# A change to a kernel

A Trainium2 kernel in raw Bass. Each change is traced through the code before it is run; then its result is given, and at the end why.

## The inputs

From the reference program:

~~~python
kernel_name = 'mk_decoder_preln_d1_seqx_r8_d90bc3'
~~~

The reference program's inputs, by name, type and shape:

~~~text
x: float32 [64, 64, 128]
ctx_1024: float32 [64, 64, 128]
L0_attn_W_DQ: float32 [128, 32]
L0_attn_b_DQ: float32 [32]
L0_attn_W_UQ: float32 [32, 1024]
L0_attn_b_UQ: float32 [1024]
L0_attn_W_DKV: float32 [128, 32]
L0_attn_b_DKV: float32 [32]
L0_attn_W_UK: float32 [32, 1024]
L0_attn_b_UK: float32 [1024]
L0_attn_W_UV: float32 [32, 1024]
L0_attn_b_UV: float32 [1024]
L0_attn_W_QR: float32 [32, 256]
L0_attn_b_QR: float32 [256]
L0_attn_W_KR: float32 [128, 32]
L0_attn_b_KR: float32 [32]
L0_attn_W_O: float32 [1024, 128]
L0_attn_b_O: float32 [128]
L0_xattn_Wg: float32 [128, 8]
L0_xattn_bg: float32 [8]
L0_xattn_W1: float32 [8, 128, 512]
L0_xattn_b1: float32 [8, 512]
L0_xattn_W2: float32 [8, 512, 128]
L0_xattn_b2: float32 [8, 128]
L0_ffn_gate_w: float32 [32, 128]
L0_ffn_gate_bias: float32 [32]
L0_ffn_w_gate: float32 [32, 64, 128]
L0_ffn_w_up: float32 [32, 64, 128]
L0_ffn_w_down: float32 [32, 128, 64]
L0_ffn_sh_gate: float32 [128, 128]
L0_ffn_sh_up: float32 [128, 128]
L0_ffn_sh_down: float32 [128, 128]
~~~

## The kernel

This version passes the check below. Parts that the changes do not touch are left out, as marked.

~~~python
import math
from contextlib import ExitStack
import concourse.bass as bass
from concourse import mybir
F32 = mybir.dt.float32
F32R = mybir.dt.float32r
U32 = mybir.dt.uint32
I32 = mybir.dt.int32
ALU = mybir.AluOpType
ACT = mybir.ActivationFunctionType
AX = mybir.AxisListType
ds = bass.ds
P = 128
T, D = 4096, 128
NT = T // P
ST = 512
NS = T // ST
TPS = ST // P
S = 64
SPT = P // S
H, DK, DC, DR = 8, 128, 32, 32
QR = DC + 1
KV = DC + DR
HP = H // 2
KR = S + QR
# ... lines 26 to 30 left out
E2, I2 = 32, 64
NP2 = E2 // 2
NC2 = NP2 + 1
GR, GE, TOPG = 8, 4, 4
NG = NC2 // 4 * 3 + 1
NP = 6
FB2 = (0, 1, 4, 5)
# ... lines 38 to 52 stand in the diff
SM_SCALE = 1.0 / math.sqrt(DK + DR)
HUGE = 1e30
LAG1, NB1, RB1, WB, XB, BB = 4, 6, 4, 3, 3, 6
LAG2, RB2, CB2, TB2 = 3, 4, 10, 6
BEHIND, EARLY = 5, 5
SC = 4
BG = 2
# ... lines 60 to 64 left out
def steps_at(i, p):
    steps = [(name, 1) for name, s in FIRST.items() if divmod(s, NC2) == (i, p)]
    return steps + [(name, j) for name, s in SLOTS.items() if name not in ("accS", "tp", "x2")
                    for j in [i + 1 if s >= 0 else i + 2] if s % NC2 == p and 2 <= j < NS]
def weighted_at():
    steps, done = {}, 0
    for n in range(NS * NC2):
        left = NS * NC2 - 1 - n
        last = max(1, done, n + 1 - min(BEHIND, left))
        steps[n], done = range(done, last), last
    assert done == NS * NC2
# ... lines 76 to 87 left out
def decoder_kernel(nc, x, ctx_in, W_DQ, b_DQ, W_UQ, b_UQ, W_DKV, b_DKV, W_UK, b_UK, W_UV, b_UV, W_QR, b_QR,
                   W_KR, b_KR, W_O, b_O, Wg, bg, W1, b1, W2, b2, gate_w, gate_bias, w_gate, w_up, w_down,
# ... lines 90 to 97 left out
    xs = nc.dram_tensor("x_sorted", (NBK * ST, D), F32, kind="Internal").ap()
    ys = nc.dram_tensor("y_sorted", (NBK * ST, D), F32, kind="Internal").ap()
    cs = nc.dram_tensor("c_rows", (NS, E2, ST), F32, kind="Internal").ap()
    xs_v, ys_v = (z.rearrange("(b p t) d -> b p t d", p=P, t=TPS) for z in (xs, ys))
    with ExitStack() as stack:
# ... lines 103 to 105 left out
        bank = [stack.enter_context(nc.psum_tensor(f"bank{i}", [P, 512], F32)) for i in range(4)]
# ... lines 107 to 110 left out
        x_all = sb("x_all", [P, NT, D])
# ... lines 112 to 115 left out
        before = sb("before", [P, GR, GR])
# ... lines 117 to 128 left out
        with ExitStack() as outer:
# ... lines 130 to 132 left out
            Nov = sb("Nov", [P, 2, D])
            obz, obb = (sb(n, [P, D]) for n in ("obz", "obb"))
# ... lines 135 to 137 left out
            bkv = sb("bkv", [2 * KV, 1])
# ... lines 139 to 157 left out
            ctxb = a("ctxb", [P, NS, TPS, P])
            cxT = a("cxT", [P, 2, 2, ST])
            lgT = a("lgT", [P, NQ, 2 * P])
            wq_a, wk_a, wv_a = (a(n, [QR, H, DK]) for n in ("wq_a", "wk_a", "wv_a"))
            wqr_a = a("wqr_a", [QR, H, DR])
            wo_a = a("wo_a", [P, H, D])
            hq = a("hq", [P, H, S])
            hk = a("hk", [P, H, DC])
            hkb = a("hkb", [P, H, 1])
            hv = a("hv", [P, H, DC])
            hvb = a("hvb", [P, H, DC])
            wdq_f, wkv_f = a("wdq_f", [P, KR]), a("wkv_f", [P, 2 * KV])
            b1f = a("b1f", [NC1, P])
            gwf = a("gwf", [E2, D])
            bo_row = a("bo_row", [1, D])
# ... lines 173 to 176 left out
            b2r = a("b2r", [E1, D])
            xn = a("xn", [P, 2, TPS, D])
            xnh, xnl = (a(n, [P, ST], F32R) for n in ("xnh", "xnl"))
            cq = a("cq", [KR, 2, ST])
            kvS = a("kvS", [2 * KV, 2, ST], F32R)
            ckvD = a("ckvD", [DC, 2, TPS * SPT, 2, S])
            kst = a("kst", [KR, 2, HP, ST])
            smax, ssum, rden = (a(n, [P, NP, H, 1]) for n in ("smax", "ssum", "rden"))
            sm = a("sm", [P, NP, H * S])
            ph = a("ph", [P, H * S])
# ... lines 187 to 189 left out
            xsb = a("xsb", [P, SC, D])
        late = stack.enter_context(ExitStack())
        bcb = allocator(late)("bcb", [P, NP2, ST])
        with ExitStack() as st:
            a = allocator(st)
            W1h, W1l, W2h, W2l = (a(n, [P, 2, F1], F32R) for n in ("W1h", "W1l", "W2h", "W2l"))
            xg = a("xg", [P, XB, TPS, D])
            xh, xl = (a(n, [P, 2, ST], F32R) for n in ("xh", "xl"))
# ... lines 198 to 200 left out
            ysb = a("ysb", [P, 2, TPS, D])
        with ExitStack() as st:
# ... lines 203 to 206 left out
            yg = a("yg", [P, 2, TPS, 2, D])
# ... lines 208 to 217 left out
            xnp = a("xnp", [P, TPS, D])
# ... lines 219 to 233 left out
        s_rope, s_bias, s_wo = (sem(n) for n in ("rope_in", "head_biases_in", "wo_in"))
        s_xin = [sem(f"x_in{i}") for i in range(3)]
# ... lines 236 to 250 left out
        s_shift, s_exp1 = sem("router1_shifted"), sem("router1_exp")
        s_picked, s_rank, s_pos, s_eb = (
            sem(n) for n in ("router1_picked", "router1_ranks", "router1_positions", "block_experts"))
        s_rows, s_rowsS = sem("rows_spread"), sem("rows_read")
        s_hps, s_hqk, s_hv = (sem(n) for n in ("heads_transposed", "hq_and_hk", "hv"))
        s_gps, s_G, s_ops, s_N = (sem(n) for n in ("absorbed", "absorbed_read", "out_products", "out_products_read"))
# ... lines 257 to 263 stand in the diff
        F = {n: sem("f2_" + n) for n in (
            "up gate act rc t dn accS tp x2 cmb1 cmb bst pstat prstd pnb pxn pxT_ps fxh xT fxl lg lgS back sc cw c_ps cT "
            "chain").split()}
        s_cs = sem("c_rows_out")
        s_bc = [sem(f"c_broadcast{g}") for g in range(4)]
        s_out = sem("out_done")
# ... lines 270 to 286 left out
        def _(sp):
            def load_x(part):
                t = (slice(0, 8), slice(8, 16), slice(16, NT))[part]
                sp.dma_start(x_all[:, t, :], x_v[:, t, :]).then_inc(s_xin[part], 16)
            def load_ctx(i):
                sp.dma_start(ctxb[:, i, :, :], ctx_v[:, i * TPS:(i + 1) * TPS, :]).then_inc(s_ctx[i // 2], 16)
            for dst, w in ((wq_a, W_UQ), (wk_a, W_UK), (wv_a, W_UV)):
                sp.dma_start(dst[0:DC, :, :], w.rearrange("c (h k) -> c h k", h=H)).then_inc(s_heads, 16)
            load_x(0)
            sp.dma_start(wqr_a[0:DC, :, :], W_QR.rearrange("c (h r) -> c h r", h=H)).then_inc(s_rope, 16)
            sp.dma_start(wqr_a[DC:QR, :, :], b_QR.rearrange("(o h r) -> o h r", o=1, h=H)).then_inc(s_rope, 16)
# ... lines 298 to 311 stand in the diff
                         wraw[:, WB - 1, 0, :].unsqueeze(1).to_broadcast([P, NBK, F1])).then_inc(s_zero, 16)
            sp.wait_ge(s_eb, 1)
            def load_raw(g):
                if g == NG - 1:
                    for n, sh in enumerate((sh_gate, sh_up, sh_down)):
                        sp.dma_start(f2_raw(g)[:, n, :], sh).then_inc(s_late, 16)
# ... lines 318 to 323 left out
                sp.dma_start(dst, src).then_inc(s_late, 16)
            def load_expert(b):
                if b == WB - 1:
                    sp.wait_ge(s_zero, 16)
                if b >= WB:
                    sp.wait_ge(B["w1l"], b - WB + 1)
                    sp.wait_ge(B["w2l"], b - WB + 1)
                if b >= BB:
                    sp.wait_ge(B["yT"], b - BB + 1)
                e = sp.value_load(ebi[0:1, b:b + 1], min_val=0, max_val=E1 - 1)
                sp.dma_start(wraw[:, b % WB, 0, :].unsqueeze(1),
                             W1[ds(e, 1), :, :].rearrange("e d f -> d e f")).then_inc(s_w[b % WB], 16)
                sp.dma_start(wraw[:, b % WB, 1, :].rearrange("p (c d) -> p c d", c=FB).unsqueeze(1),
                             W2[ds(e, 1), :, :].rearrange("e (c p) d -> p e c d", p=P)).then_inc(s_w[b % WB], 16)
                sp.dma_start(bcur[:, b % BB, :].unsqueeze(1), bT[:, ds(e, 1), :]).then_inc(s_w[b % WB], 16)
            def load_sorted(b):
                if b >= XB:
                    sp.wait_ge(B["xT_ps"], b - XB + 1)
                sp.dma_start(xg[:, b % XB, :, :], xs_v[b]).then_inc(s_xg[b % XB], 16)
            def store_sorted(b):
                sp.wait_ge(B["ysb"], b + 1)
                sp.dma_start(ys_v[b], ysb[:, b % 2, :, :]).then_inc(s_y[b % 2], 16)
            for b in range(WB):
                load_expert(b)
            for i in range(SC):
                sp.wait_ge(s_sc[i], NT // SC * 32)
# ... lines 350 to 362 left out
            def store_out(i):
                sp.wait_ge(F["x2"], i + 1)
                sp.dma_start(out_v[:, i * TPS:(i + 1) * TPS, :], x_all[:, i * TPS:(i + 1) * TPS, :]).then_inc(s_out, 16)
            def spread_c(j):
                sp.wait_ge(F["cT"], j + 1)
                for t in range(TPS):
                    sp.dma_start(cs[j][:, t * P:(t + 1) * P], cT[t * E2:(t + 1) * E2, :]).then_inc(s_cs, 16)
                sp.wait_ge(s_cs, 16 * TPS * (j + 1))
                rows = cs[j].rearrange("(k q) t -> q k t", q=2)
                for g in range(NBG):
                    at = slice(g * BG, (g + 1) * BG)
                    if j >= 1:
                        sp.wait_ge(F["t"], (j - 1) * NC2 + g * BG + 12)
                    before_it = j * NBG // 4 + g // 4
                    if before_it >= 1:
                        sp.wait_ge(s_bc[g % 4], 32 * before_it)
                    for q in range(2):
                        sp.dma_start(bcb[q * I2:(q + 1) * I2, at, :],
                                     rows[q:q + 1, at, :].to_broadcast([I2, BG, ST])).then_inc(s_bc[g % 4], 16)
            spread_c(0)
            for j in range(1, NS):
# ... lines 384 to 386 left out
            store_out(NS - 2)
            store_out(NS - 1)
            sp.wait_ge(s_out, 16 * NS)
        @block.gpsimd
        def _(pool):
            ch = Chain(pool, s_pchain)
            def split(high, low, src):
                ch.done(pool.tensor_scalar(high, src, 1.0, 0.0, ALU.mult, ALU.add))
# ... lines 395 to 404 left out
            biases = [(bkv[r * KV:r * KV + DC, :], col(b_DKV)) for r in range(2)]
            biases += [(bkv[r * KV + DC:(r + 1) * KV, :], col(b_KR)) for r in range(2)]
# ... lines 407 to 409 left out
            def rstd1(part):
                pool.wait_ge(s_stat, part + 1)
                t = slice(*PARTS[part])
                pool.tensor_tensor(mv1[:, t, 1], mv1[:, t, 1], mhalf[:, t], ALU.pow).then_inc(s_pow, 1)
            rstd1(0)
            rstd1(1)
# ... lines 416 to 419 left out
            rstd1(2)
# ... lines 421 to 437 left out
            def normalise_p(n):
                pool.wait_ge(A["rden"], n + 1)
                at = sm[:, n % NP, :].rearrange("p (h t) -> p h t", h=H)
                pool.tensor_tensor(at, at, rden[:, n % NP, :, :].to_broadcast([P, H, S]), ALU.mult)\
# ... lines 442 to 454 left out
            def router1_positions():
                pool.wait_ge(s_cnt, 1)
                pool.wait_ge(s_base, 1)
                ch.done(pool.tensor_tensor(pa[:, :, :], pa[:, :, :], nbase[:, :].unsqueeze(2).to_broadcast([P, E1, NT]),
                                           ALU.add))
                for c, chosen in enumerate((pick, pick2)):
                    ch.done(pool.tensor_tensor(chosen[:, :, :], pa[:, :, :].rearrange("p e t -> p t e"),
                                               chosen[:, :, :], ALU.mult))
                    ch.done(pool.tensor_tensor(fold[:, :, :], chosen[:, :, 0:4], chosen[:, :, 4:8], ALU.add))
# ... lines 464 to 481 stand in the diff
            def w_high(b, part):
                if part == 0:
                    pool.wait_ge(s_w[b % WB], 48 * (b // WB + 1))
                if part == 0 and b >= 2:
                    pool.wait_ge(B["up"], FB * (b - 1))
                if part == 1 and b >= 2:
                    pool.wait_ge(B["dn"], FB * (b - 1))
                pool.tensor_scalar((W1h, W2h)[part][:, b % 2, :], wraw[:, b % WB, part, :], 1.0, 0.0, ALU.mult,
                                   ALU.add).then_inc(B[("w1h", "w2h")[part]], 1)
# ... lines 491 to 495 left out
            for n in range(NCB):
# ... lines 497 to 506 left out
                pool.tensor_scalar(h1h[:, n % NB1, :], r1[:, n % RB1, :], 1.0, 0.0, ALU.mult, ALU.add)\
# ... lines 508 to 518 left out
            def rstd(j):
                pool.wait_ge(F["pstat"], j + 1)
                pool.tensor_tensor(mvp[:, :, 1], mvp[:, :, 1], meps[:, :], ALU.add).then_inc(F["prstd"], 1)
# ... lines 522 to 530 left out
            for i in range(NS):
                for p in range(NC2):
# ... lines 533 to 535 left out
                    if i + 2 < NS and p % 2 == 0 and p < 8:
                        gather(i + 2, p // 2)
        @block.scalar
        def _(act):
            def copy(dst, src):
                return act.activation(dst, src, ACT.Copy)
            for dst, b in ((wq_a, b_UQ), (wk_a, b_UK), (wv_a, b_UV)):
                act.dma_start(dst[DC:QR, :, :], b.rearrange("(o h k) -> o h k", o=1, h=H)).then_inc(s_heads, 16)
            wkv_v = wkv_f[:, :].rearrange("p (r k) -> p r k", r=2)
            for dst, src in ((wdq_f[:, 0:DC], W_DQ), (wdq_f[:, S:S + DC], W_DQ),
                             (wkv_v[:, :, 0:DC], W_DKV.unsqueeze(1).to_broadcast([P, 2, DC])),
                             (wkv_v[:, :, DC:KV], W_KR.unsqueeze(1).to_broadcast([P, 2, DR]))):
# ... lines 548 to 550 left out
            heads = [bank[3 + n][:, 0:H * QR].rearrange("p (h c) -> p h c", h=H) for n in range(3)]
# ... lines 552 to 563 left out
            def spread_rows():
# ... lines 565 to 568 left out
                copy(bT[:, :, FB:FB + 1], bank[0][:, 192:192 + E1].unsqueeze(2))
# ... lines 570 to 573 left out
            def out_absorbed():
                act.wait_ge(s_ops, 1)
                copy(Nov[:, :, :], bank[5][:, 0:2 * D].rearrange("p (k d) -> p k d", k=2))
                copy(obz[:, :], bank[5][:, 2 * D:3 * D]).then_inc(s_N, 1)
            def out_bias():
                act.wait_ge(s_ops, 2)
                copy(obb[:, :], bank[0][:, 3 * D:4 * D]).then_inc(s_N, 1)
            def normalise1(m, t):
                if m >= 2 and t == 0:
                    act.wait_ge(A["xT"], m - 1)
                at = m * TPS + t
                for part, (first, _) in enumerate(PARTS):
                    if at == first:
                        act.wait_ge(s_rstd1, part + 1)
                ins = act.activation(xn[:, m % 2, t, :], x_all[:, at, :], ACT.Identity, bias=nm1[:, at:at + 1],
                                     scale=mv1[:, at, 1:2])
                if t == TPS - 1:
                    ins.then_inc(A["xn"], 1)
            def head(name, m, part):
                q = m % 2
                if name == "xn":
                    normalise1(m, part)
                if name == "xh":
                    act.wait_ge(A["xT"], m + 1)
                    if m >= 1:
                        act.wait_ge(A["cq_ps"], m)
                    copy(xnh[:, :], bank[1][:, :]).then_inc(A["xh"], 1)
                if name == "kvS":
# ... lines 602 to 608 stand in the diff
                if name == "cqS":
                    act.wait_ge(A["cq_ps"], m + 1)
                    if m >= 2:
                        act.wait_ge(A["s_ps"], (m - 1) * TPS)
                    act.activation(cq[:, q, :], bank[3][0:KR, :], ACT.Identity, bias=bq[:, :]).then_inc(A["cq"], 1)
                if name == "kst":
                    act.wait_ge(A["k_ps"], m * HP + part + 1)
                    if m >= 2 and part == 0:
                        act.wait_ge(A["s_ps"], (m - 1) * TPS)
                    act.activation(kst[:, q, part, :], bank[2 + part % 2][0:KR, :], ACT.Identity,
                                   bias=kb[0:KR, part:part + 1]).then_inc(A["kst"], 1)
                if name == "vh":
                    act.wait_ge(A["v_ps"], m + 1)
                    if m == 0:
                        act.wait_ge(s_vzero, 1)
                    if m >= 2:
                        act.wait_ge(A["u_ps"], (m - 1) * TPS)
                    vp = bank[1][:, 0:TPS * SPT * DC].rearrange("p (b c) -> p b c", c=DC)
                    for j in range(2):
                        at = slice(j * S, (j + 1) * S)
                        ins = copy(vf[at, q, :, j, :], vp[at, :, :])
                    ins.then_inc(A["vh"], 1)
            def exponent(n):
                act.wait_ge(A["sm"], n + 1)
                at = sm[:, n % NP, :]
                act.activation(at, at, ACT.Exp, scale=SM_SCALE).then_inc(A["exp"], 1)
            def transposed_p(n):
                act.wait_ge(A["pT_ps"], n + 1)
                if n >= 1:
                    act.wait_ge(A["u_ps"], n)
                copy(ph[:, :], bank[6][:, :]).then_inc(A["ph"], 1)
# ... lines 640 to 644 left out
            for n in range(-LEAD, NT + TAIL):
                if n == -8:
                    absorbed()
                for step in head_steps(n, ("vh", "kst", "kvS", "cqS", "xh", "xn")):
                    head(*step)
# ... lines 650 to 661 left out
                if 0 <= n - LAG["exp"] < NT:
                    exponent(n - LAG["exp"])
# ... lines 664 to 666 left out
            def sorted_high(b):
# ... lines 668 to 670 left out
                copy(xh[:, b % 2, :], bank[6][:, :]).then_inc(B["xh"], 1)
            def y_out(b):
# ... lines 673 to 675 left out
                act.activation(yT[:, b % 2, :], bank[2 + b % 2][:, :], ACT.Identity, bias=bcur[:, b % BB, FB:FB + 1])\
# ... lines 677 to 683 left out
            for n in range(NCB + LAG1 + 3):
# ... lines 685 to 698 left out
                act.activation(r1[:, n % RB1, :], gate_bank1(n)[:, :], ACT.Relu, bias=bcur[:, b % BB, c:c + 1])\
                    .then_inc(B["r"], 1)
            def normalise(j):
# ... lines 702 to 704 left out
                for t in range(TPS):
                    ins = act.activation(xnp[:, t, :], x_all[:, j * TPS + t, :], ACT.Identity, bias=nb[:, t, :],
                                         scale=mvp[:, t, 1:2])
                ins.then_inc(F["pxn"], 1)
            def prep_x(j):
                act.wait_ge(F["pxT_ps"], j + 1)
                copy(fxh[:, (j % 2) * ST:(j % 2 + 1) * ST], bank[7][:, :]).then_inc(F["fxh"], 1)
                copy(xTt[:, :], bank[7][:, :]).then_inc(F["xT"], 1)
# ... lines 713 to 747 left out
            for i in range(NS):
# ... lines 749 to 765 left out
            acc_out(NS - 1)
        @block.vector
        def _(dve):
# ... lines 769 to 775 left out
            def statistics(first, last):
                for t in range(first, last):
                    ins = dve.bn_stats(st6[:, t, :], x_all[:, t, :])
                ch.done(ins)
                for t in range(first, last):
                    ins = dve.bn_aggr(mv1[:, t, :], st6[:, t, :])
                ch.done(ins)
            def variance_eps(part):
                t = slice(*PARTS[part])
                ts(mv1[:, t, 1], mv1[:, t, 1], EPS, None, ALU.add).then_inc(s_stat, 1)
            def negated_mean1(part):
                dve.wait_ge(s_pow, part + 1)
                t = slice(*PARTS[part])
                dve.scalar_tensor_tensor(nm1[:, t], mv1[:, t, 0], -1.0, mv1[:, t, 1], ALU.mult, ALU.mult)\
                    .then_inc(s_rstd1, 1)
            dve.wait_ge(s_hps, 2)
            heads_k = bank[4][:, 0:H * QR].rearrange("p (h c) -> p h c", h=H)
            dve.tensor_copy(hk[:, :, :], heads_k[:, :, 0:DC])
            dve.tensor_copy(hkb[:, :, :], heads_k[:, :, DC:QR]).then_inc(s_hqk, 1)
            dve.wait_ge(s_xin[0], 16)
            statistics(0, 4)
            variance_eps(0)
            statistics(4, 8)
            negated_mean1(0)
            variance_eps(1)
            negated_mean1(1)
            dve.wait_ge(s_xin[1], 16)
            statistics(8, 16)
            variance_eps(2)
            def keys_low():
                dve.wait_ge(s_G, 1)
                tt(GB[0:KV, :, :, :].rearrange("p k j c -> p j k c"),
                   bank[3][0:KV, :].rearrange("p (j k c) -> p j k c", j=2, k=HP),
                   GA[0:KV, :, :, :].rearrange("p k j c -> p j k c").bitcast(F32), ALU.subtract).then_inc(s_gb, 1)
            def out_bias():
                dve.wait_ge(s_small, N_SMALL)
# ... lines 812 to 826 stand in the diff
                    dve.wait_ge(s_lg1, q - 1)
                dve.tensor_copy(cxT[:, q % 2, :, :], pair_banks[:, :, :]).then_inc(s_cxT, 1)
            rev_b = rev[:, :].unsqueeze(1).to_broadcast([P, NT, E1])
            def reach_top(dst, values, top):
                ch.done(dve.tensor_reduce(top[:, :, :], values, AX.X, ALU.max))
                ch.done(tt(dst[:, :, :], values, top[:, :, :].to_broadcast([P, NT, E1]), ALU.is_equal))
# ... lines 833 to 835 left out
            def only_first(dst, k):
                ch.done(tt(dst[:, :, :], dst[:, :, :], k[:, :, :].to_broadcast([P, NT, E1]), ALU.is_equal))
            counts = bank[0][:, NT * E1:2 * NT * E1]
            within = bank[0][:, 0:NT * E1]
            def router1_pick():
                dve.wait_ge(s_rowsS, 1)
                dve.wait_ge(s_consts, N_CONSTS)
                for half in range(2):
                    dve.wait_ge(s_back, half + 1)
                    t = slice(half * NT // 2, (half + 1) * NT // 2)
                    tt(lgt[:, t, :], pair_banks[:, half, :].rearrange("p (t c) -> p t c", c=DC)[:, :, 0:E1],
                       bgb[:, :].unsqueeze(1).to_broadcast([P, NT // 2, E1]), ALU.add).then_inc(s_lgt, 1)
# ... lines 848 to 850 left out
            def router1_pick2():
                only_first(pick, key)
                ch.done(dve.scalar_tensor_tensor(pick2[:, :, :], pick[:, :, :], -HUGE, lgt[:, :, :], ALU.mult, ALU.add))
                reach_top(pick2, pick2[:, :, :], second)
            def router1_picked():
                first_key(pick2, key)
                only_first(pick2, key)
                tt(lgt[:, :, :], pick[:, :, :], pick2[:, :, :], ALU.add).then_inc(s_picked, 1)
                tt(second[:, :, :], second[:, :, :], best[:, :, :], ALU.subtract).then_inc(s_shift, 1)
            def router1_counts():
                dve.wait_ge(s_rank, 1)
                ch.done(dve.tensor_tensor_scan(cum[:, 1:1 + E1 * NT], counts,
                                               lgt[:, :, :].rearrange("p t e -> p (t e)"), 0.0, ALU.add, ALU.bypass))
                tt(pa[:, :, :].rearrange("p e t -> p (e t)"), within, cum[:, 0:E1 * NT], ALU.add).then_inc(s_cnt, 1)
            def router1_bases():
# ... lines 866 to 868 left out
                ch.done(tt(cmp8[:, :, :], ninc[:, :].unsqueeze(2).to_broadcast([P, E1, E1]),
                           thr[:, :].unsqueeze(1).to_broadcast([P, E1, E1]), ALU.is_gt))
                ch.done(dve.tensor_reduce(nblk[:, :], cmp8[:, :, :], AX.X, ALU.add))
                ch.done(tt(cmp8[:, :, :], nblk[:, :].unsqueeze(1).to_broadcast([P, E1, E1]), before[:, :, :], ALU.mult))
                ch.done(dve.tensor_reduce(nexc[:, :], cmp8[:, :, :], AX.X, ALU.add))
                dve.scalar_tensor_tensor(nbase[:, :], nexc[:, :], float(ST), starts, ALU.mult, ALU.subtract)\
                    .then_inc(s_base, 1)
            def router1_blocks():
                ch.done(tt(ninc[:, :], nexc[:, :], nblk[:, :], ALU.add))
                ch.done(tt(cmpb[:, :, :], ninc[:, :].unsqueeze(1).to_broadcast([P, NBK, E1]),
                           blk[:, :].unsqueeze(2).to_broadcast([P, NBK, E1]), ALU.is_le))
                ch.done(dve.tensor_reduce(ebf[:, :], cmpb[:, :, :], AX.X, ALU.add))
                ch.done(ts(ebf[:, :], ebf[:, :], float(E1 - 1), None, ALU.min))
                dve.tensor_copy(ebi[:, :], ebf[:, :]).then_inc(s_eb, 1)
            def router1_weights():
                dve.wait_ge(s_exp1, 1)
                ch.done(ts(key[:, :, :], second[:, :, :], 1.0, None, ALU.add))
                ch.done(dve.reciprocal(wts[:, :, 0:1], key[:, :, :]))
                ch.done(tt(wts[:, :, 1:2], wts[:, :, 0:1], second[:, :, :], ALU.mult))
            def router1(n):
# ... lines 889 to 894 left out
                if n == 4:
                    router1_picked()
                if n == 6:
                    router1_bases()
                if n == 10:
                    router1_blocks()
# ... lines 901 to 908 stand in the diff
            def head(name, m, part):
                q = m % 2
                if name == "xl":
# ... lines 912 to 918 stand in the diff
            def residual1(n):
                dve.wait_ge(A["xo"], n // TPS + 1)
                dve.wait_ge(A["o_ps"], n + 1)
                xr = x_all[:, n, :]
                tt(xr, xr, bank[0][:, 0:D], ALU.add).then_inc(A["x1"], 1)
            def scaled(m):
# ... lines 925 to 927 left out
                ts(xsb[:, m % SC, :], x_all[:, m, :], mva[:, m % 8, 0:1], mva[:, m % 8, 1:2],
                   ALU.subtract, ALU.mult).then_inc(A["xs"], 1)
            def summed(n):
                b = n % NP
                dve.wait_ge(A["exp"], n + 1)
                dve.tensor_reduce(ssum[:, b, :, :], sm[:, b, :].rearrange("p (h t) -> p h t", h=H), AX.X, ALU.add)\
                    .then_inc(A["sum"], 1)
            def maximum(n):
# ... lines 936 to 938 left out
                dve.wait_ge(A["s_ps"], n + 1)
                dve.tensor_reduce(top, banked, AX.X, ALU.max).then_inc(A["max"], 1)
                dve.wait_ge(A["max"], n + 1)
                if n >= NP:
                    dve.wait_ge(A["pT_ps"], n - NP + 1)
                tt(sm[:, b, :].rearrange("p (j k t) -> p j k t", j=2, k=HP), banked, top.to_broadcast([P, 2, HP, S]),
                   ALU.subtract).then_inc(A["sm"], 1)
            for n in range(-LEAD, NT + TAIL):
                if n == -8:
                    keys_low()
                    negated_mean1(2)
                o, u, m = n - LAG["out"], n - LAG["sum"], n - LAG["xs"]
                if n == 6:
# ... lines 952 to 962 stand in the diff
                    scaled(m)
                if 0 <= o < NT:
                    dve.wait_ge(A["x1"], o + 1)
                    dve.bn_stats(st6a[:, o % 2, :], x_all[:, o, :]).then_inc(A["bst"], 1)
                if 0 <= u < NT:
                    dve.wait_ge(A["sum"], u + 1)
                    dve.reciprocal(rden[:, u % NP, :, :], ssum[:, u % NP, :, :]).then_inc(A["rden"], 1)
                    if u >= NV:
                        dve.wait_ge(A["rden"], u + 1)
                        at = sm[:, u % NP, :].rearrange("p (h t) -> p h t", h=H)
                        tt(at, at, rden[:, u % NP, :, :].to_broadcast([P, H, S]), ALU.mult).then_inc(A["pv"], 1)
                if 0 <= o < NT:
                    dve.wait_ge(A["bst"], o + 1)
                    dve.bn_aggr(mva[:, o % 8, :], st6a[:, o % 2, :]).then_inc(A["mva"], 1)
                    if o % 2 == 1:
                        dve.wait_ge(A["mva"], o + 1)
                        at = mva[:, (o - 1) % 8:(o - 1) % 8 + 2, 1]
# ... lines 980 to 992 stand in the diff
                tt(xl[:, b % 2, :], bank[6][:, :], xh[:, b % 2, :].bitcast(F32), ALU.subtract).then_inc(B["xl"], 1)
            def w1_low(b):
                dve.wait_ge(B["w1h"], b + 1)
                tt(W1l[:, b % 2, :], wraw[:, b % WB, 0, :], W1h[:, b % 2, :].bitcast(F32), ALU.subtract)\
                    .then_inc(B["w1l"], 1)
            w1_low(0)
# ... lines 999 to 1020 left out
            def combine(j, h):
                dve.wait_ge(s_yg[j % 2][h], 64 * (j // 2 + 1))
                for c in range(2):
                    if c == 1:
                        dve.wait_ge(F["cmb1"], 2 * j + h + 1)
                    for t in (2 * h, 2 * h + 1):
                        xr = x_all[:, j * TPS + t, :]
                        ins = dve.scalar_tensor_tensor(xr, yg[:, j % 2, t, c, :], wts[:, j * TPS + t, c:c + 1], xr,
                                                       ALU.mult, ALU.add)
                    ins.then_inc(F[("cmb1", "cmb")[c]], 1)
                dve.wait_ge(F["cmb"], 2 * j + h + 1)
                for t in (2 * h, 2 * h + 1):
                    ins = dve.bn_stats(st6p[:, t, :], x_all[:, j * TPS + t, :])
# ... lines 1034 to 1047 left out
            def low_x(j):
                dve.wait_ge(F["fxh"], j + 1)
                dve.wait_ge(F["xT"], j + 1)
                at = slice((j % 2) * ST, (j % 2 + 1) * ST)
                tt(fxl[:, at], bank[7][:, :], fxh[:, at].bitcast(F32), ALU.subtract).then_inc(F["fxl"], 1)
            def residual(j):
                dve.wait_ge(F["tp"], j + 1)
                xr = x_all[:, j * TPS:(j + 1) * TPS, :]
                tt(xr, xr, bank[7][:, :].rearrange("p (t d) -> p t d", t=TPS), ALU.add).then_inc(F["x2"], 1)
            def route_groups(j):
                dve.wait_ge(F["sc"], j + 1)
                pc.done(tt(sb_s[:, :, :], scores[:, :, :], gbias[:, :].unsqueeze(1).to_broadcast([P, TPS, E2]), ALU.add))
                v = sb_s[:, :, :].rearrange("p t (g e) -> p (t g) e", e=GE)
                tt(pairs[:, :, 0:3], v[:, :, 0:3], v[:, :, 1:4], ALU.add)
                tt(pairs[:, :, 3:5], v[:, :, 0:2], v[:, :, 2:4], ALU.add)
                pc.done(tt(pairs[:, :, 5:6], v[:, :, 0:1], v[:, :, 3:4], ALU.add))
                pc.done(dve.tensor_reduce(gsc[:, :, :].rearrange("p t g -> p (t g)"), pairs[:, :, :], AX.X, ALU.max))
            def route_rank(j):
# ... lines 1066 to 1074 left out
                pc.done(tt(msk[:, :, :].rearrange("p t (g e) -> p (t g) e", e=GE),
                           sb_s[:, :, :].rearrange("p t (g e) -> p (t g) e", e=GE),
                           grep[:, :, :].rearrange("p t g -> p (t g)").unsqueeze(2).to_broadcast([P, TPS * GR, GE]),
# ... lines 1078 to 1087 left out
            def route_weights(j):
                pc.done(tt(rep[:, :, :], rep[:, :, :], msk[:, :, :], ALU.not_equal))
                pc.done(tt(rep[:, :, :], rep[:, :, :], scores[:, :, :], ALU.mult))
                pc.done(dve.tensor_reduce(csum[:, :, :], rep[:, :, :], AX.X, ALU.add))
                pc.done(ts(csum[:, :, :], csum[:, :, :], 1e-20, None, ALU.add))
# ... lines 1093 to 1095 left out
                dve.scalar_tensor_tensor(cw[:, :, :], rep[:, :, :], SCALE2,
                                         csum[:, :, :].to_broadcast([P, TPS, E2]), ALU.mult, ALU.mult)\
# ... lines 1098 to 1132 left out
            for i in range(NS):
# ... lines 1134 to 1144 left out
            residual(NS - 1)
        @block.tensor
        def _(pe):
            mm = pe.matmul
            def transpose(dst, src):
                n = src.shape[0]
                return pe.transpose(dst, src, ident[0:n, 0:n])
            def unread(where, count):
# ... lines 1153 to 1165 stand in the diff
                    mm(bank[3][r * S:r * S + DC, h * S:(h + 1) * S], hk[:, h, :], hq[:, h, :], start=True, stop=True)
            pe.wait_ge(s_rope, 16 * 2)
            for h in range(H):
                for r in range(2):
                    mm(bank[3][r * S + DC:(r + 1) * S, h * S:(h + 1) * S], wqr_a[:, h, :], ident[0:QR, 0:S],
                       start=True, stop=True)
            for h in range(H):
# ... lines 1173 to 1179 stand in the diff
                for at, r in ((64, gbrow), (48, brow)):
                    mm(bank[0][:, at:at + r.shape[1]], ones_r[:, :], r[:, :], start=True, stop=True)
                transpose(bank[0][:, 0:NC1], b1f[:, :])
                transpose(bank[0][:, 192:192 + E1], b2r[:, :])
                transpose(bank[0][:, 128:128 + E2], gwf[:, :]).then_inc(s_rows, 1)
            def context(q):
                if q >= 1:
# ... lines 1187 to 1211 left out
            def out_absorbed():
                pe.wait_ge(s_hv, 1)
                pe.wait_ge(s_wo, 16)
                pe.wait_ge(s_G, 2)
                for h in range(H):
                    at = slice(h % 4 * DC, (h % 4 + 1) * DC)
                    mm(bank[5][at, h // 4 * D:(h // 4 + 1) * D], hv[:, h, :], wo_a[:, h, :], start=True, stop=True)
                for h in range(H):
                    at = slice(h % 4 * DC, (h % 4 + 1) * DC)
                    ins = mm(bank[5][at, 2 * D:3 * D], hvb[:, h, :], wo_a[:, h, :], start=(h < 4), stop=(h >= 4))
                ins.then_inc(s_ops, 1)
            def out_bias():
# ... lines 1224 to 1226 left out
                mm(bank[0][:, 3 * D:4 * D], onesM[:, :], obz[:, :], start=True, stop=True).then_inc(s_ops, 1)
            def ranks():
                pe.wait_ge(s_picked, 1)
                pe.wait_ge(s_N, 2)
# ... lines 1231 to 1233 left out
            def three(dst, wh, wl, xh, xl, start=True, stop=True):
                mm(dst, wh, xh, start=start, stop=False)
                mm(dst, wh, xl, start=False, stop=False)
                return mm(dst, wl, xh, start=False, stop=stop)
            def blocks(ap, b):
                return ap.rearrange("p (c b s) -> p c b s", b=SPT, s=S)[:, :, b, :]
            def head(name, m, part):
                q = m % 2
                if name == "xT":
                    pe.wait_ge(A["xn"], m + 1)
                    if m >= 2:
                        pe.wait_ge(A["vh"], m - 1)
                    for t in range(TPS):
                        ins = transpose(bank[1][:, t * P:(t + 1) * P], xn[:, q, t, :])
                    ins.then_inc(A["xT"], 1)
                if name == "kv":
                    pe.wait_ge(A["xl"], m + 1)
                    if m == 0:
                        pe.wait_ge(s_gsplit, 1)
                    if m >= 1:
                        pe.wait_ge(A["kst"], (m - 1) * HP + 3)
                    three(bank[2][:, :], wkvh[:, :], wkvl[:, :], xnh[:, :], xnl[:, :]).then_inc(A["kv_ps"], 1)
                if name == "cq":
                    if m >= 1:
                        pe.wait_ge(A["kst"], m * HP)
                    three(bank[3][0:KR, :], wdqh[:, :], wdql[:, :], xnh[:, :], xnl[:, :]).then_inc(A["cq_ps"], 1)
# ... lines 1260 to 1265 stand in the diff
                        pe.wait_ge(A["cq"], m + 1)
                    if part >= 2:
                        pe.wait_ge(A["kst"], m * HP + part - 1)
                    dst = bank[2 + part % 2][0:KR, :]
                    for g, start in ((GA, True), (GB, False)):
                        ins = mm(dst, g[:, part, :, :].rearrange("p j c -> p (j c)")[:, 0:KR], kvS[:, q, :],
                                 start=start, stop=not start)
                    ins.then_inc(A["k_ps"], 1)
                if name == "v":
                    pe.wait_ge(A["kvh"], m + 1)
                    pe.wait_ge(A["xl"], min(m + 2, NS))
                    for b in range(TPS * SPT):
                        ins = transpose(bank[1][:, b * DC:(b + 1) * DC],
                                        ckvD[:, q, b, :, :].rearrange("p j s -> p (j s)"))
                    ins.then_inc(A["v_ps"], 1)
            def output(n):
# ... lines 1282 to 1286 left out
                for c in range(2):
                    ins = mm(bank[0][:, 0:D], uS[:, c, :], Nov[:, c, :], start=(c == 0), stop=(c == 1))
                ins.then_inc(A["o_ps"], 1)
            def transposed_p(n):
                if n < NV:
                    pe.wait_ge(A["p"], n + 1)
                else:
                    pe.wait_ge(A["pv"], n - NV + 1)
                if n == 0:
                    pe.wait_ge(s_lgt, 1)
                if n >= 1:
                    pe.wait_ge(A["ph"], n)
                for c in range(H // 2):
                    ins = transpose(bank[6][:, c * P:(c + 1) * P], sm[:, n % NP, c * P:(c + 1) * P])
                ins.then_inc(A["pT_ps"], 1)
            def values(n):
                m, t = n // TPS, n % TPS
                if t == 0:
                    pe.wait_ge(A["vh"], m + 1)
                pe.wait_ge(A["ph"], n + 1)
                if n == 0:
                    pe.wait_ge(s_N, 2)
# ... lines 1309 to 1311 left out
                for b in range(SPT):
                    for c in range(2):
                        p_c = ph[:, :].rearrange("p (k c b s) -> p k c b s", c=2, b=SPT, s=S)[:, :, c, b, :]
# ... lines 1315 to 1318 left out
            def score(n):
                m, t = n // TPS, n % TPS
                if t == 0:
                    pe.wait_ge(A["kst"], (m + 1) * HP)
                    pe.wait_ge(A["cq"], m + 1)
                if n == 0:
                    pe.wait_ge(s_G, 2)
                    pe.wait_ge(s_N, 1)
                if n >= 1:
                    pe.wait_ge(A["sm"], n)
                for b in range(SPT):
                    at = slice(t * P + b * S, t * P + (b + 1) * S)
                    for j in range(2):
                        rows = slice(j * S, j * S + QR)
                        ins = mm(score_banks[b * S:(b + 1) * S, j, 0:HP * S].rearrange("p (k t) -> p k t", k=HP),
                                 cq[rows, m % 2, at], kst[rows, m % 2, :, at], start=True, stop=True)
                ins.then_inc(A["s_ps"], 1)
            for n in range(-LEAD, NT + TAIL):
# ... lines 1337 to 1340 left out
                for step in head_steps(n, ("xT", "kv", "cq", "keys", "v")):
                    head(*step)
# ... lines 1343 to 1347 left out
                    logits1(CTX["product"].index(n))
                if n in CTX["back"]:
                    logits_back(CTX["back"].index(n))
                if n in CTX["turn"]:
                    context(CTX["turn"].index(n))
                if n == -6:
# ... lines 1354 to 1359 stand in the diff
                    ranks()
            pe.wait_ge(A["x1"], NT)
            for m in range(NT - 6, NT):
                pe.wait_ge(s_sc[m % SC], 32 * (m // SC + 1))
                for c in range(9):
                    mm(bank[0][:, c % 3 * D:(c % 3 + 1) * D], tri[:, :], onesM[:, :], start=True, stop=True)
            def to_features(b):
                pe.wait_ge(s_xg[b % XB], 16 * (b // XB + 1))
                if b >= 1:
                    pe.wait_ge(B["xl"], b)
# ... lines 1370 to 1372 left out
            def expert_up(n):
                b, c = n // FB, n % FB
                if c == 0:
                    pe.wait_ge(B["xl"], b + 1)
# ... lines 1377 to 1380 left out
                three(gate_bank1(n)[:, :], W1h[:, b % 2, at], W1l[:, b % 2, at], xh[:, b % 2, :], xl[:, b % 2, :])\
# ... lines 1382 to 1439 left out
            def to_tokens(j):
                pe.wait_ge(F["accS"], j + 1)
                if j + 2 < NS:
# ... lines 1443 to 1453 left out
            def prep_logits(j):
                pe.wait_ge(F["xT"], j + 1)
# ... lines 1456 to 1476 left out
            for i in range(NS):
# ... lines 1478 to 1495 left out
            for n in range(NS * NC2 - LAG2, NS * NC2):
                for m in steps[n]:
                    down_product(m)
            to_tokens(NS - 1)
# ... lines 1500 to 1518 left out
~~~

## The check

Each version is built for the chip and then run in the instruction-level simulator with its race detector on. The run must end, and the outputs must be finite and agree with the reference within bounds. A version can fail by a data race, a semaphore race, a deadlock, NaN or inf, wrong values, a read of memory that it has not written, or a refusal by the build. The simulator fills memory that was never written with NaN and refuses most reads of bytes that still belong to an earlier tile.

## Change 1, to the kernel above

~~~diff
--- before.py
+++ after.py
@@ -38,15 +38,16 @@
 SCALE2 = 2.5
 EPS = 1e-5
 HEAD = dict(xn=((-12, 0), (-11, 1), (-9, 2), (-9, 3)), xT=((-7, 0),), xh=((-6, 0),), xl=((-6, 0),), kv=((-5, 0),),
-            cq=((-5, 0),), kvS=((-4, 0),), cqS=((-3, 0),), kvlo=((-3, 0),),
+            cq=((-5, 0),), kvS=((-4, 0),), cqS=((-3, 0),), kvlo=((-4, 0),),
             keys=((-3, 0), (-3, 1), (-2, 2), (-2, 3)), kst=((-2, 0), (-2, 1), (-1, 2), (-1, 3)), v=((0, 0),), vh=((1, 0),))
 LAG = dict(exp=1, sum=2, norm=3, pT=4, u=5, out=6, rstd=7, xs=9, scatter=9)
 LEAD = 12
 TAIL = 10
+PB = 4
 NV = NT - 3
 NQ = 4
 CTX = dict(turn=(-6, -4, -3, -2), copy=(-4, -3, -2, -1), product=(-3, -2, -1, 0), read=(-2, -1, 0, 1), back=(1, 2))
-PARTS = ((0, 4), (4, 8), (8, 16), (16, 24), (24, 32))
+PARTS = ((0, 4), (4, 8), (8, 16), (16, 32))
 def head_steps(n, names):
     return [(name, (n - offset) // TPS, part) for name in names for offset, part in HEAD[name]
             if (n - offset) % TPS == 0 and 0 <= (n - offset) // TPS < NS]
@@ -257,7 +258,7 @@
         s_gsplit, s_gb, s_orow, s_cnt = sem("attn_weights_split"), sem("keys_low"), sem("orow"), sem("counts_read")
         s_f2ps, s_f2h, s_f2l = sem("f2_transposed"), sem("f2_high"), sem("f2_low")
         A = {n: sem("at_" + n) for n in (
-            "xn xo xT xh xl kv_ps kvh kv cq_ps cq k_ps kst v_ps vh s_ps max sm exp sum rden p pv pT_ps ph "
+            "xn xo xT xh xl kv_ps kvs kvh kv cq_ps cq k_ps kst v_ps vh s_ps max sm exp sum rden p pv pT_ps ph "
             "u_ps uh o_ps x1 bst mva eps rstd xs").split()}
         B = {n: sem("f1_" + n) for n in (
             "xT_ps xh xl up r hh hl dn yT yt_ps ysb w1h w1l w2h w2l").split()}
@@ -298,14 +299,14 @@
             load_x(1)
             for i in range(0, 4):
                 load_ctx(i)
-            sp.dma_start(wo_a[:, :, :], W_O.rearrange("(h k) d -> k h d", h=H)).then_inc(s_wo, 16)
             for dst, src in ((wg_a[:, 0:E1], Wg), (brow[:, :], row(bg)), (gbrow[:, :], row(gate_bias)),
                              (b1f[:, :], b1.rearrange("e (b p) -> (e b) p", p=P)), (gwf[:, :], gate_w),
                              (b2r[:, :], b2), (bo_row[:, :], row(b_O))):
                 sp.dma_start(dst, src).then_inc(s_small, 16)
+            load_x(2)
+            sp.dma_start(wo_a[:, :, :], W_O.rearrange("(h k) d -> k h d", h=H)).then_inc(s_wo, 16)
             for i in range(4, NS):
                 load_ctx(i)
-            load_x(2)
             sp.wait_ge(s_ctx[NQ - 1], 32)
             sp.wait_ge(s_zsrc, 1)
             sp.dma_start(xs_v.rearrange("b p t d -> p b (t d)"),
@@ -464,18 +465,23 @@
                     ch.done(pool.tensor_tensor(fold[:, :, 0:2], fold[:, :, 0:2], fold[:, :, 2:4], ALU.add))
                     ch.done(pool.tensor_tensor(posf[:, :, c:c + 1], fold[:, :, 0:1], fold[:, :, 1:2], ALU.add))
                 pool.tensor_copy(posi[:, :, :], posf[:, :, :]).then_inc(s_pos, 1)
+            def add_out_bias(m):
+                pool.wait_ge(A["xn"], m + 1)
+                xr = x_all[:, m * TPS:(m + 1) * TPS, :]
+                pool.tensor_tensor(xr, xr, obb[:, :].unsqueeze(1).to_broadcast([P, TPS, D]), ALU.add).then_inc(A["xo"], 1)
             for n in range(NT + TAIL):
                 m = n - LAG["norm"]
                 if 0 <= m < NV:
                     normalise_p(m)
-                if n == 1:
-                    rstd1(3)
-                if n == 7:
-                    rstd1(4)
-                    router1_positions()
+                if n == 4:
+                    pool.wait_ge(s_N, 2)
+                if 4 <= n < 4 + PB:
+                    add_out_bias(n - 4)
                 m = n - LAG["rstd"]
                 if 0 <= m < NT and m % 2 == 1:
                     rstd_pair(m)
+                if n == 7:
+                    router1_positions()
                 m = n - LAG["scatter"]
                 if 0 <= m < NT:
                     scatter(m)
@@ -602,7 +608,7 @@
                     act.wait_ge(A["kv_ps"], m + 1)
                     if m == 0:
                         act.wait_ge(s_bias, N_BIAS)
-                    act.activation(kvS[:, q, :], bank[2][:, :], ACT.Identity, bias=bkv[:, :])
+                    act.activation(kvS[:, q, :], bank[2][:, :], ACT.Identity, bias=bkv[:, :]).then_inc(A["kvs"], 1)
                     act.activation(ckvD[:, q, :, :, :], bank[2][0:DC, :].rearrange("p (b s) -> p b s", s=S).unsqueeze(2)
                                    .to_broadcast([DC, TPS * SPT, 2, S]), ACT.Identity, bias=bkv[0:DC, :])\
                         .then_inc(A["kvh"], 1)
@@ -812,15 +818,14 @@
                 dve.wait_ge(s_N, 1)
                 tt(obz[0:1, :], obz[0:1, :], bo_row[:, :], ALU.add).then_inc(s_orow, 1)
             def statistics_rest(n):
+                if n == -4:
+                    dve.wait_ge(s_xin[2], 16)
+                if -4 <= n <= -1:
+                    statistics(32 + 4 * n, 36 + 4 * n)
                 if n == -1:
-                    dve.wait_ge(s_xin[2], 16)
-                if n in (-1, 0, 5, 6):
-                    first = {-1: 16, 0: 20, 5: 24, 6: 28}[n]
-                    statistics(first, first + 4)
-                if n in (0, 6):
-                    variance_eps(3 if n == 0 else 4)
-                if n in (3, 8):
-                    negated_mean1(3 if n == 3 else 4)
+                    variance_eps(3)
+                if n == 2:
+                    negated_mean1(3)
             def context(q):
                 dve.wait_ge(s_ctp, q + 1)
                 if q >= 2:
@@ -901,8 +906,6 @@
                 if n == NT + 2:
                     router1_weights()
             def add_out_bias(m):
-                if m == 0:
-                    dve.wait_ge(s_N, 2)
                 dve.wait_ge(A["xn"], m + 1)
                 xr = x_all[:, m * TPS:(m + 1) * TPS, :]
                 tt(xr, xr, obb[:, :].unsqueeze(1).to_broadcast([P, TPS, D]), ALU.add).then_inc(A["xo"], 1)
@@ -912,7 +915,7 @@
                     dve.wait_ge(A["xh"], m + 1)
                     tt(xnl[:, :], bank[1][:, :], xnh[:, :].bitcast(F32), ALU.subtract).then_inc(A["xl"], 1)
                 if name == "kvlo":
-                    dve.wait_ge(A["kvh"], m + 1)
+                    dve.wait_ge(A["kvs"], m + 1)
                     at = kvS[KV:2 * KV, q, :]
                     dve.scalar_tensor_tensor(at, bank[2][KV:2 * KV, :], bkv[KV:2 * KV, :], at.bitcast(F32),
                                              ALU.add, ALU.subtract).then_inc(A["kv"], 1)
@@ -952,11 +955,6 @@
                     router1_counts()
                 if 0 <= o < NT:
                     residual1(o)
-                if n == 0:
-                    head("kvlo", 1, 0)
-                for name, j, part in head_steps(n, ("kvlo",)):
-                    if j != 1:
-                        head(name, j, part)
                 if 0 <= u < NT:
                     summed(u)
                 if 0 <= m < NT:
@@ -980,13 +978,13 @@
                         ts(at, at, EPS, None, ALU.add).then_inc(A["eps"], 1)
                 if 0 <= n < NT:
                     maximum(n)
-                for step in head_steps(n, ("xl",)):
+                for step in head_steps(n, ("xl", "kvlo")):
                     head(*step)
                 if n in CTX["copy"]:
                     context(CTX["copy"].index(n))
                 statistics_rest(n)
                 router1(n)
-                if n % TPS == 0 and 4 <= n < NT + 4:
+                if n % TPS == 0 and PB <= (n - 4) // TPS < NS:
                     add_out_bias((n - 4) // TPS)
             def sorted_low(b):
                 dve.wait_ge(B["xh"], b + 1)
@@ -1153,13 +1151,13 @@
                 for _ in range(count):
                     mm(where[:, 0:P], ident[:, :], ident[:, :], start=True, stop=True)
             pe.wait_ge(s_ident, 1)
-            unread(bank[6], 14)
+            unread(bank[6], 5)
             pe.wait_ge(s_heads, 16 * 6)
             for n, w in enumerate((wq_a, wk_a, wv_a)):
                 for h in range(H):
                     ins = transpose(bank[3 + n][:, h * QR:(h + 1) * QR], w[:, h, :])
                 ins.then_inc(s_hps, 1)
-            unread(bank[6], 4)
+            unread(bank[6], 2)
             pe.wait_ge(s_hqk, 2)
             for h in range(H):
                 for r in range(2):
@@ -1173,7 +1171,7 @@
                 j, k = h // HP, h % HP
                 ins = mm(bank[4][j * S:(j + 1) * S, k:k + 1], hq[:, h, :], hkb[:, h, :], start=True, stop=True)
             ins.then_inc(s_gps, 1)
-            unread(bank[6], 8)
+            unread(bank[6], 3)
             def spread_rows():
                 pe.wait_ge(s_consts, 3)
                 pe.wait_ge(s_small, N_SMALL)
@@ -1260,6 +1258,7 @@
                 if name == "keys":
                     if part == 0:
                         pe.wait_ge(A["kv"], m + 1)
+                        pe.wait_ge(A["kvh"], m + 1)
                         if m == 0:
                             pe.wait_ge(s_gb, 1)
                     if part == 1:
@@ -1354,6 +1353,8 @@
                     spread_rows()
                 if n == -3:
                     out_absorbed()
+                if n == 2:
+                    unread(bank[0], 4)
                 if n == 3:
                     out_bias()
                 if n == 5:
~~~

### Trace

1. Diff in order, facts only.
- HEAD: `kvlo` offset goes from -3 to -4. New `PB = 4`. PARTS loses a boundary: (16,24),(24,32) become (16,32).
- A gains semaphore `kvs`.
- SP: `load_x(2)` and the `wo_a` load change places among the loads (s_xin[2], s_wo).
- Pool: new `add_out_bias` on `x_all`, `obb`, A["xo"]; the calls `rstd1(3)` at n == 1 and `rstd1(4)` at n == 7 go; `router1_positions` moves behind `rstd_pair`.
- ACT: the `kvS` activation increments `kvs`.
- DVE `statistics_rest`: new schedule. `add_out_bias` loses its s_N wait. `kvlo` waits `kvs`; the kvlo calls move behind `maximum`. DVE adds the bias only for m >= PB.
- PE: `unread` counts fall; `keys` part 0 also waits `kvh`; `unread(bank[0], 4)` is new at n == 2.

2. kvlo, bank 2. ACT writes all of `kvS[:, q, :]` and increments kvs, then reads `bank[2][0:DC]`, partitions 0-31. DVE then reads `bank[2][KV:2 * KV]`, partitions 64-127. Do the two reads collide? The Trainium skill's PSUM page states that different quadrants of one bank may be accessed at the same time; 0-31 is quadrant 0 and 64-127 is quadrants 2 and 3. The `kvS` rows DVE reads back are complete at kvs = m+1. No collision.

3. Overwrite of bank 2 by `keys` part 0 (`bank[2 + part % 2]`). The old kvlo wait on kvh covered ACT's `ckvD` read through A["kv"]. The new kvlo no longer implies it. The added `pe.wait_ge(A["kvh"], m + 1)` restores that order. Part 1 goes to bank 3.

4. Order of kvlo in the loops. kvlo(m) is at DVE n = 4m-4: -4, 0, 4, ..., 24. For m = 1, n = 0, it stands behind `maximum(0)`, which needs score(0) from PE iteration 0. keys(1) part 0 is at PE n = 1, later than score(0). For m = 7, kvlo is at 24 and keys at 25, the same relation. ACT's kvS(m) at 4m-4 needs PE's kv at 4m-5 and DVE's xl at 4m-6. No cycle shows here.

5. SP moves. The loads up to `load_x(2)` have no printed waits among them, so s_xin[2] reaches 16 before DVE's wait at n = -4 can matter. `wo_a` still increments s_wo once, and PE waits `s_wo, 16`.

6. Statistics. n = -4 gives tiles 16-20, -3 gives 20-24, -2 gives 24-28, -1 gives 28-32. `variance_eps(3)` at n = -1 covers `slice(16, 32)` and raises s_stat to 4. All of `bn_aggr` was closed by `ch.done`. These are complete and in the right order.

7. Bias on Pool. Calls n = 4..7 give m = 0..3, after `pool.wait_ge(s_N, 2)` and `A["xn"], m + 1`. xn(3) is at ACT n = -9 + 12 = 3. Both operands are SBUF fp32 on Pool, which is legal. DVE's m = 4 falls at n = 20, since (20-4)//4 = 4. Is DVE's increment of xo to 5 ordered after Pool's four? `residual1(12)` at n = 18 waits `A["xo"], 4`, before DVE's first increment. That same chain orders DVE's reading of obb behind s_N = 2, so the lost wait does no harm. The residual for n < 16 reads x_all behind the matching xo.

8. `unread(bank[0], 4)` at PE n == 2 writes `bank[0][:, 0:128]`. Among its earlier contents are those of `spread_rows` at n == -6, read by ACT's `spread_rows`. Its call site on ACT is left out. score(0) makes PE wait for kst of part 3, ACT n = -1, an in-order queue; whether ACT's row reads stand before that is not printed. The first output product, lag 6, is at n = 6, and `ranks` writes at n == 5; both are later PE writes. Nothing shown makes this a conflict.

9. Reciprocal standard deviations. `rstd1(part)` waits `s_stat, part + 1`, applies `ALU.pow` to `mv1[:, t, 1]` and is the only printed line with `.then_inc(s_pow, 1)`. Who calls it now? Pool's prelude prints `rstd1(0)`, `rstd1(1)`, `rstd1(2)`. The loop's calls for 3 and 4 are deleted, and the loop body after the change prints `normalise_p`, the s_N wait, `add_out_bias`, `rstd_pair`, `router1_positions` and `scatter`, with no `rstd1`. So s_pow ends at 3.

10. Could a left-out Pool line call `rstd1(3)`? Those lines are the same in both versions. In the passing version such a call would take the power twice on tiles 16-23 and give wrong statistics, so it cannot be there.

11. The waiter. DVE at n == 2 runs `negated_mean1(3)`, whose first line is `dve.wait_ge(s_pow, part + 1)`, that is s_pow >= 4. With s_pow at 3, DVE stops for good after `maximum(2)`. `maximum(3)` never runs; PE's `score(4)` needs A["sm"] >= 4 and gets 3. ACT's normalise1 at tile 16 (m = 4, n = 4) needs s_rstd1 = 4, which only the blocked line would give. Pool then stops when its waits run dry, and SP cannot reach s_eb, which DVE raises at n = 10.

12. Weighing. The kvlo move, the two-engine xo semaphore and the bias move hold on the printed lines; the bank 0 filler is only partly visible. The missing fourth `rstd1` call is certain on every schedule and met at DVE's n = 2. The forecast is a hang: DVE waits for s_pow = 4 while Pool issues only three increments.

Verdict before the run: it deadlocks (chance of passing: 4 in 100).

### Result

The version deadlocked.

~~~text
DeadlockException: Deadlock detected!
simulate(): machine quiescent with 21 timeline(s) still parked — deadlock:
  core 0 I-1112: parked on SemWait { wait: SyncWait { sync_type: semaphore, id: 189, ant_name: Some("at_rden"), wait_mode: sem_ge_imm, wait_value: Some(2), wait_reg: None }, receive_overhead_ns: 35 }
  core 0 I-2223: parked on SemWait { wait: SyncWait { sync_type: semaphore, id: 140, ant_name: Some("ln1_rstd"), wait_mode: sem_ge_imm, wait_value: Some(4), wait_reg: None }, receive_overhead_ns: 8 }
  core 0 I-3837: parked on SemWait { wait: SyncWait { sync_type: semaphore, id: 139, ant_name: Some("ln1_pow"), wait_mode: sem_ge_imm, wait_value: Some(4), wait_reg: None }, receive_overhead_ns: 7 }
[cut]
~~~

## Trying a fix

Steps 9 and 11 found this. `ln1_pow` at 4 is DVE's wait in `negated_mean1(3)`; `ln1_rstd` at 4 is ACT's for tile 16; `at_rden` at 2 is Pool's in `normalise_p(1)`. The repair must supply `rstd1(3)` on Pool before that; the rest is cut.

~~~diff
--- before.py
+++ after.py
@@ -474,4 +474,6 @@
                 if 0 <= m < NV:
                     normalise_p(m)
+                if n == 1:
+                    rstd1(3)
                 if n == 4:
                     pool.wait_ge(s_N, 2)
~~~

Pool reached `normalise_p(1)` in the failed run, so it passes n == 1 without needing DVE to get past its wait at n == 2. There `rstd1(3)` waits for the `s_stat` value 4 raised at DVE n == -1, covers tiles 16 to 31 and raises `s_pow` to 4. No new cycle appears. The remaining risk is a fault the hang hid, chiefly the filler in bank 0 or the bias on Pool, whose neighbours are partly left out. A pass is likely. Chance of passing: 87 in 100.

The patched version passed the check.

The pass confirms that the fourth `s_pow` increment was what the simulator lacked; it does not prove the bank 0 filler or the bias on Pool singly, and the patched version was not run on a chip. The patch cures the fault, since `rstd1(3)` also does needed arithmetic. It takes back only the deletion of the call `rstd1(3)` at n == 1; that call now covers the merged part, and the old call for part 4 stays out. The wait at n == 1 holds back none of the loop's printed work: the next printed step, `normalise_p(0)` at n == 3, needs `A["rden"]` from DVE's n == 2, which comes after DVE has raised `s_stat` to 4 at n == -1.

## Why change 1 failed

The rule comes from the code: `negated_mean1(part)` waits for `s_pow` at `part + 1`, and the only printed increment of `s_pow` is in Pool's `rstd1`, so each entry of `PARTS` needs one call. The earlier kernel was protected by its loop calls at n == 1 and n == 7. By the code a chip would hang too, because no instruction makes the fourth increment (not run).

The trace in hindsight. Step 9 decided it by counting the calls left for `s_pow`; step 10 excluded a hidden call and step 11 followed the wait to DVE at n == 2. These three hold, as does step 11's recount of tile 16 and of `score(4)`.

Step 11 left Pool's stop vague: it is `normalise_p(1)` at n == 4, before the bias move of step 7. Step 5 drew too much from the absence of waits: it shows that SP issues `load_x(2)` without help from DVE, not that the data has landed by DVE's n == -4. The wait on `s_xin[2]` makes a late landing safe. Step 8 rested partly on left-out lines, and step 4 took the place of `score(0)` from a call that is not printed. The patched version keeps the filler and the moved `kvlo` and passes, which settles them for the simulator only.

To carry over. When a change merges or renumbers the parts of a pipeline that spans several engines, list for each part every stage's call and count the increments against the highest `part + 1` waited for. A deleted call may stay out if its part no longer exists and a remaining call covers its data, as with `rstd1(4)` here. Otherwise its work and its increment must still be supplied, at a place that is reached without needing the wait they release.
